# A change to a kernel

A Trainium2 kernel in raw Bass. Each change is traced through the code before it is run; then its result is given, and at the end why.

## The inputs

From the reference program:

~~~python
kernel_name = 'mk_seq_postln_d1_jaxref_r4_702da6'
_drawn_inputs = setup_inputs
def setup_inputs(seed: int=0):
    np.random.seed(seed)
    _w = jnp.asarray
    def _L0_attn_setup():
        import jax, jax.numpy as jnp
        import numpy as np
        B, T, D = (4, 512, 256)
        def ste_sign(x):
            return jax.lax.stop_gradient(jnp.sign(x) - x) + x
        key = jax.random.key(seed)
        kx, kq, kk, kv = jax.random.split(key, 4)
        return {'x': jax.random.normal(kx, (B, T, D), dtype=jnp.float32), 'bv_q': jax.random.normal(kq, (D,), dtype=jnp.float32) * 0.02, 'bv_k': jax.random.normal(kk, (D,), dtype=jnp.float32) * 0.02, 'bv_v': jax.random.normal(kv, (D,), dtype=jnp.float32) * 0.02}
    _L0_attn_in = _L0_attn_setup()
    def _L0_ffn_setup():
        import math
        import jax, jax.numpy as jnp
        import numpy as np
        CAPACITY_FACTOR = 1.25
        key = jax.random.key(seed)
        ks = jax.random.split(key, 5)
        B, S, H, F, E = (4, 1024, 256, 256, 32)
        scale_in = 1.0 / math.sqrt(H)
        scale_mid = 1.0 / math.sqrt(F)
        return {'x': jax.random.normal(ks[0], (B, S, H), dtype=jnp.float32), 'w_router': jax.random.normal(ks[1], (H, E), dtype=jnp.float32) * scale_in, 'w_gate': jax.random.normal(ks[2], (E, H, F), dtype=jnp.float32) * scale_in, 'w_up': jax.random.normal(ks[3], (E, H, F), dtype=jnp.float32) * scale_in, 'w_down': jax.random.normal(ks[4], (E, F, H), dtype=jnp.float32) * scale_mid}
    _L0_ffn_in = _L0_ffn_setup()
    _d = {'L0_attn_x': _L0_attn_in['x'], 'L0_attn_bv_q': _L0_attn_in['bv_q'], 'L0_attn_bv_k': _L0_attn_in['bv_k'], 'L0_attn_bv_v': _L0_attn_in['bv_v'], 'L0_ffn_w_router': _L0_ffn_in['w_router'], 'L0_ffn_w_gate': _L0_ffn_in['w_gate'], 'L0_ffn_w_up': _L0_ffn_in['w_up'], 'L0_ffn_w_down': _L0_ffn_in['w_down']}
    _x0 = _d['L0_attn_x']
    _d['L0_attn_x'] = jax.random.normal(jax.random.fold_in(jax.random.key(seed), 1), (4, 2048, 256), dtype=_x0.dtype)
    del _x0
    return _d
def setup_inputs(seed=0):
    import zlib
    import numpy as np
    out = dict(_drawn_inputs(seed))
    spreads = {}
    factors = {}
    for name, (base, spread) in spreads.items():
        noise = np.random.default_rng([zlib.crc32(name.encode()), seed]).standard_normal(out[name].shape)
        drawn = base * np.exp(spread * noise) if base else spread * noise
        out[name] = jnp.asarray(drawn.astype(out[name].dtype))
    for name, factor in factors.items():
        out[name] = (out[name] * factor).astype(out[name].dtype)
    return out
~~~

## The kernel

This version passes the check below. Parts that the changes do not touch are left out, as marked.

~~~python
from contextlib import ExitStack
import numpy as np
import concourse.bass as bass
from concourse import mybir
ALU = mybir.AluOpType
ACT = mybir.ActivationFunctionType
AX_X = mybir.AxisListType.X
F32 = mybir.dt.float32
F32R = mybir.dt.float32r
BF16 = mybir.dt.bfloat16
U32 = mybir.dt.uint32
P = 128
EPS = 1e-5
MASKED = -30000.0
SKIP = 65536.0
NOBODY = 1 << 20
GT = 4
GQ = GT * P
WRING = 5
SB = 4
PV = SB
SUM = {0: (4, 4), 1: (10, 13), 2: (25, 25), 3: (41, 41)}
STATS = {3: 3, 0: 7, 1: 16, 2: 26}
NORM = {3: (6, 6, 7, 7), 0: (11, 11, 12, 13), 1: (21, 22, 23, 23), 2: (29, 31, 31, 31)}
TURN = {3: 6, 0: 11, 1: 20, 2: 30}
COPY = {3: 8, 0: 16, 1: 27, 2: 33}
ROUTE = {3: 8, 0: 15, 1: 25, 2: 31}
PICK = {3: 9, 0: 19, 1: 27, 2: 34}
COUNT = {3: 9, 0: 18, 1: 27, 2: 34}
EXPS = {3: 12, 0: 20, 1: 29, 2: 38}
PLACE = {3: 12, 0: 23, 1: 31, 2: 38}
GATE = {3: (13, 16), 0: (20, 21), 1: (28, 30), 2: (38, 39)}
AHEAD = (0, 1)
SIGN = {2: 3, 3: 19, 0: 27, 1: 32}
PREP = {2: 3, 3: 16, 0: 25, 1: 34}
QUERY = {2: 6, 3: 19, 0: 30, 1: 39}
KEY = {1: (1, 4), 2: (10, 10), 3: (20, 22), 0: (37, 38)}
VHIGH = {2: 13, 3: 27, 0: 33, 1: 39}
def kernel_body(nc, x, bv_q, bv_k, bv_v, w_router, w_gate, w_up, w_down, out):
    B, T, D = x.shape
    E, _, F = w_gate.shape
    NT = B * T // P
    NG = T // GQ
    DC, FC = D // P, F // P
    N_TOK = B * T
    CAP = -(-5 * N_TOK // (4 * E))
    ROW = D + 2
    CT = -(-CAP // P)
    CFULL = CAP // P
    CREST = CAP - CFULL * P
    SLOTS = E * CAP
    ZR = 2
    assert NG == 4 and DC == 2 and FC == 2 and NT == 64 and CREST > 0 and E == 32
    STEPS = [(g, j) for g in range(NG) for j in range(GT * g + GT)]
    OFF = [0, 4, 12, 24]
    NS = len(STEPS)
    END = [OFF[g] + GT * g + GT for g in range(NG)]
    U = 4
    assert (E - 4) % U == 0
    out_rows = out.rearrange("b t d -> (b t) d")
    buf = nc.dram_tensor("expert_rows", [SLOTS, ROW], F32)
    buf_rows = buf.ap()
    with ExitStack() as ctx:
        def sb(name, shape, dt):
            return ctx.enter_context(nc.sbuf_tensor(name, shape, dt))
        def sem(name):
            return ctx.enter_context(nc.semaphore(name))
        ps = ctx.enter_context(nc.psum_tensor("ps", [P, 8, 512], F32))
        ident = sb("ident", [P, P], F32)
        identb = sb("identb", [P, P], BF16)
        tri = sb("tri", [P, P], BF16)
        onesb = sb("onesb", [P, P], BF16)
        maskb = sb("maskb", [P, P], BF16)
        iota_d = sb("iota_d", [P, GT, E], F32)
# ... lines 75 to 87 left out
        k_t = sb("k_t", [P, DC, T], BF16)
        a_buf = sb("a_buf", [P, 3 * FC * CAP], F32)
        hl_ring = sb("hl_ring", [P, 2, WRING, GQ], F32R)
        res_even = sb("res", [P, GT, D], F32)
        stats = sb("stats", [P, 2, GT, 6], F32)
        mv = sb("mv", [P, GT, 2], F32)
        small = sb("small", [P, 8, GT], F32)
        xrow = sb("xrow", [P, 2, GT, ROW], F32)
        alone = sb("alone", [P, 2, GT, D], F32)
        x1_t = sb("x1_t", [P, DC, GQ], F32)
        top = sb("top", [P, GT], F32)
        cand = sb("cand", [P, GT, E], F32)
        topd = sb("topd", [P, GT], F32)
        hot = sb("hot", [P, GT, E], BF16)
        below = sb("below", [P, GT, E], F32)
        sg = sb("sg", [P, 2, GT, E], F32)
        quot = sb("quot", [P, GT, E], F32)
        pm = sb("pm", [P, GT, E], F32)
        hots = sb("hots", [P, E], F32)
        seen = sb("seen", [P, E], BF16)
        rt = sb("rt", [P, 6, GT], F32)
        slot = sb("slot", [P, 2, GT], U32)
        raw = xall[:, 0:6 * U, :].rearrange("p (s k) f -> p s k f", k=6)
        w_h, w_l = (v_hl[:, n, 0:4 * 2, :].rearrange("p (s k) f -> p s k f", s=2) for n in range(2))
        r_flat = hl_ring[:, :, :, :].rearrange("p a r t -> p (a r t)")
        XN = DC * CAP
        x_h, x_l = (r_flat[:, n * 2 * XN:(n + 1) * 2 * XN].rearrange("p (s k t) -> p s k t", s=2, t=CAP)
                    for n in range(2))
        HN = FC * CAP
        act_s = a_buf[:, 0:HN].rearrange("p (k t) -> p k t", k=FC)
        act_h = a_buf[:, HN:3 * HN].rearrange("p (s k t) -> p s k t", s=2, t=CAP)
        xs = sb("xs", [P, U, CT, ROW], F32)
        zero = xs[:, 0, :, :].rearrange("p a w -> p (a w)")[:, 0:ZR * ROW]
        RO = CT * ROW
# ... lines 122 to 160 left out
        route_step = sem("route_step")
        hot_ready = sem("hot_ready")
        below_ready = sem("below_ready")
        sg_ready = sem("sg_ready")
        counts_done = sem("counts_done")
        pos_read = sem("pos_read")
        seen_ready = sem("seen_ready")
        gate_step = sem("gate_step")
        gate_ready = sem("gate_ready")
        slot_ready = sem("slot_ready")
# ... lines 171 to 194 left out
        os_out = [sem(f"os_out{i}") for i in range(2)]
        def atleast(eng, s, value, settle=False):
            if isinstance(value, int) and value <= 0:
                return
            if settle and not isinstance(value, int):
                value = eng.to_reg(value)
                eng.wait_ge(consts, 10)
            eng.wait_ge(s, value)
        block = ctx.enter_context(nc.Block())
        M0, M1 = 6, 7
        RN = 8
        def cols(k):
            g, j = STEPS[k]
            return g, j, max(0, j - GT * g) * P
        @block.sync
        def _(sp):
            def load_x(b, q):
                src = x[b, q * GQ:(q + 1) * GQ, :].rearrange("(i p) d -> p i d", p=P)
                sp.dma_start(xall[:, bass.ds(b * (T // P) + GT * q, GT), :], src).then_inc(x_in[q], 16)
# ... lines 214 to 225 left out
            def store_alone(G, par):
                atleast(sp, alone_ready, G + 1)
                dst = out_rows[bass.ds(G * GQ, GQ), :].rearrange("(i p) d -> p i d", p=P)
                sp.dma_start(dst, alone[:, par, :, :]).then_inc(alone_out[par], 16)
# ... lines 230 to 235 left out
            def load_raw(e, s):
                for n, w in enumerate((w_gate, w_up, w_down)):
                    sp.dma_start(raw[:, s, 2 * n:2 * n + 2, :],
                                 w[e].rearrange("(c p) f -> p c f", p=P)).then_inc(raw_in[s], 16)
            def load_xs(e, s):
                rows = buf_rows[bass.ds(e * CAP, CAP), :]
                sp.dma_start(xs[:, s, 0:CFULL, :],
                             rows[0:CFULL * P, :].rearrange("(i p) w -> p i w", p=P)).then_inc(xs_in[s], 16)
                sp.dma_start(xs[0:CREST, s, CFULL, :], rows[CFULL * P:CAP, :]).then_inc(xs_in[s], 16)
            last = (B - 1) * NG
            for s in range(U):
# ... lines 247 to 267 left out
        def _(pool):
# ... lines 269 to 274 left out
            g_.memset(identb[:, :], 0.0).then_inc(consts_step, 1)
            g_.memset(tri[:, :], 1.0).then_inc(consts_step, 1)
            g_.memset(maskb[:, :], 0.0).then_inc(consts_step, 1)
            g_.memset(onesb[:, :], 1.0).then_inc(consts, 1)
            g_.memset(mhalf[:, :], -0.5).then_inc(consts, 1)
            g_.memset(mone[:, :], -1.0).then_inc(consts, 1)
# ... lines 281 to 293 left out
            def values_signed(b, q):
                atleast(pool, x_in[q], (b + 1) * 16, settle=True)
                atleast(pool, v_ready, b * NG + q, settle=True)
                g_.tensor_tensor(v_f32, xall[:, bass.ds(b * (T // P) + GT * q, GT), :],
                                 bv_row[:, :].unsqueeze(1).broadcast_to([P, GT, D]), ALU.mult).then_inc(vs_ready, 1)
            def values_low(b, q):
                sl = slice(GT * q, GT * q + GT)
                atleast(pool, vh_ready, b * NG + q + 1, settle=True)
                g_.tensor_tensor(v_hl[:, 1, sl, :], v_f32, v_hl[:, 0, sl, :].bitcast(F32), ALU.subtract)\
                    .then_inc(v_ready, 1)
            def rstd(G, par):
# ... lines 305 to 308 left out
                var = mv[:, :, 1]
                g_.tensor_scalar(small[:, 0, :], var, EPS, None, ALU.add).then_inc(rstd_step, 1)
                g_.tensor_tensor(small[:, 6, :], mv[:, :, 0], mone[:, :], ALU.mult).then_inc(rstd_step, 1)
                atleast(pool, rstd_step, base + 2, settle=True)
                g_.tensor_tensor(small[:, 1, :], small[:, 0, :], mhalf[:, :], ALU.pow).then_inc(rstd_step, 1)
                atleast(pool, rstd_step, base + 3, settle=True)
                g_.tensor_tensor(small[:, 7, :], small[:, 6, :], small[:, 1, :], ALU.mult).then_inc(rstd_step, 1)
                g_.tensor_tensor(small[:, 2, :], var, small[:, 1, :], ALU.mult).then_inc(rstd_step, 1)
                atleast(pool, rstd_step, base + 5, settle=True)
                g_.tensor_tensor(small[:, 3, :], small[:, 2, :], small[:, 1, :], ALU.mult).then_inc(rstd_step, 1)
                atleast(pool, rstd_step, base + 6, settle=True)
                g_.tensor_scalar(small[:, 4, :], small[:, 3, :], EPS / 4, None, ALU.add).then_inc(rstd_step, 1)
                atleast(pool, rstd_step, base + 7, settle=True)
                g_.tensor_tensor(small[:, 5, :], small[:, 4, :], mhalf[:, :], ALU.pow).then_inc(rstd_step, 1)
            def rows_alone(G, half, par):
                atleast(pool, rstd_step, G * RN + RN, settle=True)
                atleast(pool, x1_ready, (G + 1) * GT, settle=True)
                atleast(pool, alone_out[par], half * 16, settle=True)
                g_.tensor_tensor(alone[:, par, :, :], xrow[:, par, :, 0:D],
                                 small[:, 5, :].unsqueeze(2).broadcast_to([P, GT, D]), ALU.mult)\
                    .then_inc(alone_ready, 1)
                g_.tensor_copy(xrow[:, par, :, D + 1].bitcast(U32), tok[:, :]).then_inc(tok_step, 1)
                atleast(pool, tok_step, G * 2 + 1, settle=True)
                g_.tensor_scalar(tok[:, :], tok[:, :], float(GQ), None, ALU.add).then_inc(tok_step, 1)
                atleast(pool, tok_step, G * 2 + 2, settle=True)
            def scatter(G, par):
                atleast(pool, gate_ready, G + 1, settle=True)
                atleast(pool, slot_ready, G + 1, settle=True)
                for i in range(GT):
                    g_.indirect_dma_start(
                        out=buf_rows, out_offset=bass.IndirectOffsetOnAxis(ap=slot[:, par, i:i + 1], axis=0),
                        in_=xrow[:, par, i, :], in_offset=None, bounds_check=SLOTS - 1,
                        oob_is_err=False).then_inc(scattered[par], 16)
            def batch(b, first, last):
                n = b * NG
                if not first:
                    rstd(n - 1, 1)
                    rows_alone(n - 1, 2 * b - 1, 1)
                rstd(n, 0)
                values_signed(b, 2)
                values_low(b, 2)
                rows_alone(n, 2 * b, 0)
                if not first:
                    scatter(n - 1, 1)
                rstd(n + 1, 1)
                values_signed(b, 3)
                if first:
                    pool.wait_ge(zero_out, 16 * (SLOTS // (P * ZR)))
                rows_alone(n + 1, 2 * b, 1)
                scatter(n, 0)
                rstd(n + 2, 0)
                values_low(b, 3)
                if not last:
                    values_signed(b + 1, 0)
                rows_alone(n + 2, 2 * b + 1, 0)
                scatter(n + 1, 1)
                if not last:
                    values_low(b + 1, 0)
                    values_signed(b + 1, 1)
                scatter(n + 2, 0)
                if not last:
                    values_low(b + 1, 1)
# ... lines 371 to 380 left out
            last = (B - 1) * NG
            def numbers(R, n):
                e, p = R * U + n, n % 2
                atleast(pool, xs_in[n % U], 32 * (R + n // U + 1), settle=True)
                if n // 2 > 1 or not isinstance(R, int) or R > 0:
                    atleast(pool, os_out[p], 16 * CT * (R * (U // 2) + n // 2 - 1), settle=True)
                for t, rows in ((slice(0, CFULL), P), (slice(CFULL, CT), CREST)):
                    g_.tensor_copy(ids[0:rows, n % U, t], xs[0:rows, n % U, t, D + 1].bitcast(U32))\
                        .then_inc(ids_half, 1)
                atleast(pool, ids_half, 2 * e + 2, settle=True)
                pool.sem_inc(ids_ready, 1)
            def second_rstd(R, n):
                e, p = R * U + n, n % 2
                atleast(pool, zmv_ready, (e + 1) * CT, settle=True)
                g_.tensor_scalar(zrs[:, p, 0, :], zmv[:, p, :, 1], EPS / 4, None, ALU.add).then_inc(zr_step, 1)
                g_.tensor_tensor(zrs[:, p, 3, :], zmv[:, p, :, 0], mone[:, 0:CT], ALU.mult).then_inc(zr_step, 1)
                atleast(pool, zr_step, 3 * e + 2, settle=True)
                g_.tensor_tensor(zrs[:, p, 1, :], zrs[:, p, 0, :], mhalf[:, 0:CT], ALU.pow)\
                    .then_inc(zr_step, 1)
                atleast(pool, zr_step, 3 * e + 3, settle=True)
                g_.tensor_tensor(zrs[:, p, 2, :], zrs[:, p, 3, :], zrs[:, p, 1, :], ALU.mult)\
                    .then_inc(zrs_ready, 1)
            def store(R, n, tiles=range(CT)):
                e, p = R * U + n, n % 2
                atleast(pool, ids_ready, e + 1, settle=True)
                for t in tiles:
                    atleast(pool, os_ready, e * CT + t + 1, settle=True)
                    rows = P if t < CFULL else CREST
                    g_.indirect_dma_start(
                        out=out_rows, out_offset=bass.IndirectOffsetOnAxis(ap=ids[0:rows, n % U, t:t + 1], axis=0),
                        in_=o_s[0:rows, p, t, :], in_offset=None, bounds_check=N_TOK - 1,
                        oob_is_err=False).then_inc(os_out[p], 16)
            rstd(last + 3, 1)
            rows_alone(last + 3, 2 * B - 1, 1)
# ... lines 415 to 417 left out
            def turn(R, n):
                if n >= 3:
                    store(R, n - 3, range(1))
                if n >= 2:
                    second_rstd(R, n - 2)
                numbers(R, n)
                if n >= 3:
                    store(R, n - 3, range(1, CT))
# ... lines 426 to 431 left out
            RL = (E - 4) // U
# ... lines 433 to 443 left out
        def _(act):
            s_ = nc.scalar
            act.wait_ge(consts, 10)
            s_.activation(spare[:, :], spare[:, :], ACT.Sigmoid).then_inc(table_ready, 1)
            act.wait_ge(small_in, 64)
            s_.activation(bsgn[:, :, :], bvec[:, :, :], ACT.Sign).then_inc(bsgn_ready, 1)
            s_.activation(bv_row[:, :], bv_row[:, :], ACT.Sign).then_inc(bsgn_ready, 1)
            act.wait_ge(bsgn_ready, 2)
            def signs(b, q):
                act.wait_ge(x_in[q], (b + 1) * 16)
                atleast(act, sgn_turned, b * NG + q)
                s_.activation(sgn[:, :, :], xall[:, bass.ds(b * (T // P) + GT * q, GT), :], ACT.Sign)\
                    .then_inc(sgn_ready, 1)
            def values_high(b, q):
                act.wait_ge(vs_ready, b * NG + q + 1)
                atleast(act, pv_done, (b - 1) * NS + OFF[3] + GT * q + GT)
                s_.activation(v_hl[:, 0, GT * q:GT * q + GT, :], v_f32, ACT.Copy).then_inc(vh_ready, 1)
            def keys(b, q, c):
                n = b * NG + q
                act.wait_ge(qt_ready, n + 1)
                s_.activation(k_t[:, c, q * GQ:(q + 1) * GQ], q_t[:, c, q * GQ:(q + 1) * GQ], ACT.Copy,
                              scale=qk_sgn[:, c:c + 1]).then_inc(kt_ready, 1)
            def weights(b, k):
                g, j, lo = cols(k)
                n = b * NS + k
                act.wait_ge(scores_ready, n + 1)
                atleast(act, pv_done, n - WRING + 1)
                s_.activation(hl_ring[:, 0, k % WRING, lo:GQ], ps[:, k % SB, lo:GQ], ACT.Sigmoid, scale=0.25)\
                    .then_inc(ah_ready, 1)
                s_.activation(ps[:, k % SB, lo:GQ], ps[:, k % SB, lo:GQ], ACT.Sigmoid, scale=0.25)\
                    .then_inc(a_ready, 1)
            def normalise(G, turn, par, tiles=range(GT)):
                act.wait_ge(rstd_step, G * RN + 4)
                atleast(act, scattered[par], turn * 16 * GT)
                for i in tiles:
                    s_.activation(xrow[:, par, i, 0:D], res[par][:, i, :], ACT.Identity,
                                  bias=small[:, 7, i:i + 1], scale=small[:, 1, i:i + 1]).then_inc(x1_ready, 1)
            def copy_x1t(G):
                act.wait_ge(x1_turned, G + 1)
                atleast(act, logits_done, G)
                for c in range(DC):
                    s_.activation(x1_t[:, c, :], ps[:, M0 + c, :], ACT.Copy).then_inc(x1t_ready, 1)
            def gates(G):
                act.wait_ge(below_ready, G + 1)
                atleast(act, gate_ready, G)
                s_.activation(sg[:, 0, :, :], below[:, :, :], ACT.Sigmoid).then_inc(sg_ready, 1)
                s_.activation(sg[:, 1, :, :], below[:, :, :], ACT.Sigmoid, scale=-1.0).then_inc(sg_ready, 1)
            def high_weights(R, n):
                e, s, p = R * U + n, n % U, n % 2
                act.wait_ge(raw_in[s], 48 * (R + n // U + 1))
                atleast(act, gu_done, FC * (e - 1))
                atleast(act, wl_ready, e - 1)
                s_.activation(w_h[:, p, :, :], raw[:, s, 0:4, :], ACT.Copy).then_inc(wh_ready, 1)
            def batch(b, first, last):
                for k in range(NS):
                    weights(b, k)
                    for g in (3, 0, 1, 2):
                        if g == 3 and first:
                            continue
                        bb = b - 1 if g == 3 else b
                        turn = 2 * b + {3: -1, 0: 0, 1: 0, 2: 1}[g]
                        for i in range(GT):
                            if k == NORM[g][i]:
                                normalise(bb * NG + g, turn, g % 2, range(i, i + 1))
                        if k == COPY[g]:
                            copy_x1t(bb * NG + g)
                        if k == EXPS[g]:
                            gates(bb * NG + g)
                    if first and k == 3:
                        values_high(0, 1)
                    for q in range(NG):
                        for c in range(DC):
                            if k == KEY[q][c] and not (q == 0 and last):
                                keys(b + 1 if q == 0 else b, q, c)
                        if q in AHEAD and last:
                            continue
                        bb = b + 1 if q in AHEAD else b
                        if k == SIGN[q]:
                            signs(bb, q)
                        if k == VHIGH[q]:
                            values_high(bb, q)
                    if last and k in (NS - 4, NS - 2):
                        act.wait_ge(pv_done, (B - 1) * NS + OFF[3] + 2 * GT)
                        high_weights(0, (k - NS + 4) // 2)
# ... lines 528 to 540 left out
            act.wait_ge(table_ready, 1)
            s_.activation(spare[:, :], spare[:, :], ACT.Silu).then_inc(table_ready, 1)
            def high_x(R, n):
                e, p = R * U + n, n % 2
                act.wait_ge(xs_turned, e + 1)
                atleast(act, gu_done, FC * (e - 1))
                atleast(act, xl_ready, e - 1)
                s_.activation(x_h[:, p, :, :], ps[:, 0:DC, 0:CAP], ACT.Copy).then_inc(xh_ready, 1)
            def silu(R, n, f):
                e = R * U + n
                act.wait_ge(gu_done, FC * e + f + 1)
                atleast(act, h_ready, FC * (e - 1) + f + 1)
                s_.activation(act_s[:, f, :], ps[:, 2 + 2 * f, 0:CAP], ACT.Silu).then_inc(silu_ready, 1)
            def second_norm(R, n):
                e, p = R * U + n, n % 2
                act.wait_ge(zrs_ready, e + 1)
                atleast(act, os_out[p], 16 * CT * (R * (U // 2) + n // 2))
                for t in range(CT):
                    rows = P if t < CFULL else CREST
                    s_.activation(o_s[0:rows, p, t, :], z[0:rows, p, t, :], ACT.Identity,
                                  bias=zrs[0:rows, p, 2, t:t + 1], scale=zrs[0:rows, p, 1, t:t + 1])\
                        .then_inc(os_ready, 1)
            def turn(R, n, ahead=True):
                if ahead and n >= 1:
                    high_weights(R, n + 1)
                silu(R, n, 0)
                if ahead:
                    high_x(R, n + 1)
                if n >= 2:
                    second_norm(R, n - 2)
                silu(R, n, 1)
# ... lines 572 to 579 left out
            RL = (E - 4) // U
# ... lines 581 to 585 left out
        def _(pe):
            mm = nc.tensor.matmul
            def keep_warm(n, bank=0, moving=q_t[:, 0, 0:GQ]):
                for _ in range(n):
                    mm(ps[:, bank, 0:moving.shape[-1]], onesb[:, :], moving, start=True, stop=True)
# ... lines 591 to 624 left out
            def turn_signs(b, q):
                n = b * NG + q
                pe.wait_ge(sgn_ready, n + 1)
                o = ps[:, M1, :].bitcast(BF16).rearrange("p (c t) -> p c t", c=DC)
                for c in range(DC):
                    for i in range(GT):
                        last = nc.tensor.transpose(o[:, c, i * P:(i + 1) * P], sgn[:, i, c * P:(c + 1) * P],
                                                   identb[:, :])
                last.then_inc(sgn_turned, 1)
            def turn_x1(G, par):
                for i in range(GT):
                    pe.wait_ge(x1_ready, G * GT + i + 1)
                    for c in range(DC):
                        last = nc.tensor.transpose(ps[:, M0 + c, i * P:(i + 1) * P],
                                                   xrow[:, par, i, c * P:(c + 1) * P], ident[:, :])
                last.then_inc(x1_turned, 1)
            def router(G):
                pe.wait_ge(x1t_ready, DC * (G + 1))
                for i in range(GT):
                    for c in range(DC):
                        last = mm(ps[:, M0, i * E:(i + 1) * E], x1_t[:, c, i * P:(i + 1) * P], w_r[:, c, :],
                                  start=(c == 0), stop=(c == DC - 1))
                last.then_inc(logits_done, 1)
            def counts(G):
                pe.wait_ge(hot_ready, G + 1)
                pe.wait_ge(seen_ready, G + 1)
                for i in range(GT):
                    o = ps[:, M0, i * E:(i + 1) * E]
                    mm(o, tri[:, :], hot[:, i, :], start=True, stop=False)
                    for h in range(i):
                        mm(o, onesb[:, :], hot[:, h, :], start=False, stop=False)
                    last = mm(o, onesb[:, :], seen[:, :], start=False, stop=True)
                last.then_inc(counts_done, 1)
            def batch(b, first, last):
                for k in range(NS):
                    if k + SB < NS:
                        scores(b, k + SB)
                    elif not last:
                        scores(b + 1, k + SB - NS)
                    values(b, k)
                    for g in (3, 0, 1, 2):
                        if g == 3 and first:
                            continue
                        G = (b - 1 if g == 3 else b) * NG + g
                        if k == TURN[g]:
                            prepared = b * NG + 2 + sum(PREP[q] < k for q in (2, 3, 0, 1))
                            if last:
                                prepared = min(prepared, B * NG)
                            atleast(pe, pos_read, G)
                            pe.wait_ge(qt_ready, prepared)
                            turn_x1(G, g % 2)
                        if k == ROUTE[g]:
                            router(G)
                        if k == COUNT[g]:
                            counts(G)
                    for q in range(NG):
                        if k == PREP[q] and not (q in AHEAD and last):
                            bb = b + 1 if q in AHEAD else b
                            atleast(pe, qt_ready, bb * NG + q)
                            turn_signs(bb, q)
# ... lines 685 to 691 left out
            for k in range(SB):
                scores(0, k)
            keep_warm(2, bank=M0)
            batch(0, True, False)
            for b in range(1, B - 1):
                batch(b, False, False)
            batch(B - 1, False, True)
            G = B * NG - 1
            pe.wait_ge(al_ready, B * NS)
            keep_warm(14)
            pe.wait_ge(pos_read, G)
            turn_x1(G, 1)
            router(G)
            keep_warm(6)
            counts(G)
            keep_warm(44)
            def turn_x(R, n):
                e, s = R * U + n, n % U
                pe.wait_ge(xs_in[s], 32 * (R + n // U + 1))
                atleast(pe, xh_ready, e)
                atleast(pe, xl_ready, e)
                for c in range(DC):
                    for t in range(CT):
                        m = P if t < CFULL else CREST
                        last = nc.tensor.transpose(ps[:, c, t * P:t * P + m], xs[0:m, s, t, c * P:(c + 1) * P],
                                                   ident[0:m, 0:m])
                last.then_inc(xs_turned, 1)
            def gate_up(R, n, f):
                e, p = R * U + n, n % 2
                if f == 0:
                    pe.wait_ge(wl_ready, e + 1)
                    pe.wait_ge(xh_ready, e + 1)
                    pe.wait_ge(xl_ready, e + 1)
                atleast(pe, h_ready, FC * (e - 1) + f + 1)
                for u in range(2):
                    o = ps[:, 2 + 2 * f + u, 0:CAP]
                    for c in range(DC):
                        wh = w_h[:, p, 2 * u + c, f * P:(f + 1) * P]
                        wl = w_l[:, p, 2 * u + c, f * P:(f + 1) * P]
                        mm(o, wh, x_h[:, p, c, :], start=(c == 0), stop=False)
                        mm(o, wh, x_l[:, p, c, :], start=False, stop=False)
                        last = mm(o, wl, x_h[:, p, c, :], start=False, stop=(c == DC - 1))
                last.then_inc(gu_done, 1)
            def down(R, n):
                e, s, p = R * U + n, n % U, n % 2
                pe.wait_ge(h_ready, FC * (e + 1))
                pe.wait_ge(raw_in[s], 48 * (R + n // U + 1))
                atleast(pe, z_step, e * CT)
                for t in range(CT):
                    m = P if t < CFULL else CREST
                    o = ps[0:m, 6 + t // 2, (t % 2) * D:(t % 2 + 1) * D]
                    for f in range(FC):
                        last = mm(o, act_h[:, p, f, t * P:t * P + m], raw[:, s, 4 + f, :], start=(f == 0),
                                  stop=(f == FC - 1))
                    last.then_inc(y_done, 1)
            def turn(R, n, ahead=True):
                gate_up(R, n, 0)
                if ahead:
                    turn_x(R, n + 1)
                if n >= 1:
                    down(R, n - 1)
                gate_up(R, n, 1)
            pe.wait_ge(below_ready, B * NG)
            pe.wait_ge(pos_read, B * NG)
            turn_x(0, 0)
            keep_warm(8, bank=M0)
            turn(0, 0)
            turn(0, 1)
            with pe.Fori(0, (E - 4) // U) as R:
                for n in range(2, 2 + U):
                    turn(R, n)
            RL = (E - 4) // U
            turn(RL, 2)
            turn(RL, 3, ahead=False)
            down(RL, 3)
        @block.vector
        def _(dve):
            v_ = nc.vector
            dve.wait_ge(bsgn_ready, 1)
            v_.tensor_tensor(qk_sgn[:, :], bsgn[:, 0, :], bsgn[:, 1, :], ALU.mult).then_inc(qksgn_ready, 1)
            v_.memset(seen[:, :], 0.0).then_inc(seen_ready, 1)
            dve.wait_ge(qksgn_ready, 1)
            dve.wait_ge(consts, 10)
            def queries(b, q):
                n = b * NG + q
                dve.wait_ge(sgn_turned, n + 1)
                o = ps[:, M1, :].bitcast(BF16).rearrange("p (c t) -> p c t", c=DC)
                v_.tensor_copy(q_t[:, :, q * GQ:(q + 1) * GQ], o).then_inc(qt_ready, 1)
            def low(b, k):
                g, j, lo = cols(k)
                n = b * NS + k
                r = k % WRING
                dve.wait_ge(ah_ready, n + 1)
                dve.wait_ge(a_ready, n + 1)
                atleast(dve, pv_done, n - WRING + 1)
                v_.tensor_tensor(hl_ring[:, 1, r, lo:GQ], ps[:, k % SB, lo:GQ],
                                 hl_ring[:, 0, r, lo:GQ].bitcast(F32), ALU.subtract).then_inc(al_ready, 1)
            def residual(G, i, done, par):
                dve.wait_ge(pv_done, done)
                atleast(dve, x1_ready, (G - 1) * GT)
                v_.tensor_tensor(res[par][:, i:i + 2, :], ps[:, PV + i // 2, :].rearrange("p (i d) -> p i d", d=D),
                                 xall[:, bass.ds(G * GT + i, 2), :], ALU.add).then_inc(res_ready, 2)
            def row_statistics(G, i, par):
                dve.wait_ge(res_ready, G * GT + i + 2)
                for t in (i, i + 1):
                    v_.bn_stats(stats[:, par, t, :], res[par][:, t, :]).then_inc(stats_step, 1)
            def statistics(G, par):
                row_statistics(G, GT - 2, par)
                dve.wait_ge(stats_step, (G + 1) * GT)
                atleast(dve, rstd_step, G * RN, settle=True)
                for i in range(GT):
                    v_.bn_aggr(mv[:, i, :], stats[:, par, i, :]).then_inc(mv_ready, 1)
            SN = 7
            def pick(G, part):
                base = G * SN
                if part == 0:
                    dve.wait_ge(logits_done, G + 1)
                    logits = ps[:, M0, 0:GT * E].rearrange("p (i e) -> p i e", e=E)
                    v_.tensor_reduce(top[:, :], logits, AX_X, ALU.max).then_inc(route_step, 1)
                    dve.wait_ge(route_step, base + 1)
                    atleast(dve, sg_ready, 2 * G)
                    v_.tensor_tensor(below[:, :, :], logits, top[:, :].unsqueeze(2).broadcast_to([P, GT, E]),
                                     ALU.subtract).then_inc(below_ready, 1)
                    return
                dve.wait_ge(below_ready, G + 1)
                v_.scalar_tensor_tensor(out=cand[:, :, :], in0=below[:, :, :], scalar=0.0, in1=iota_d[:, :, :],
                                        op0=ALU.is_equal, op1=ALU.mult).then_inc(route_step, 1)
                dve.wait_ge(route_step, base + 2)
                v_.tensor_reduce(topd[:, :], cand[:, :, :], AX_X, ALU.max).then_inc(route_step, 1)
                dve.wait_ge(route_step, base + 3)
                v_.tensor_tensor(hot[:, :, :], iota_d[:, :, :],
                                 topd[:, :].unsqueeze(2).broadcast_to([P, GT, E]), ALU.is_equal)\
                    .then_inc(hot_ready, 1)
            def place(G, par):
                base = G * SN + 3
                dve.wait_ge(counts_done, G + 1)
                v_.tensor_tensor(pm[:, :, :], hot[:, :, :],
                                 ps[:, M0, 0:GT * E].rearrange("p (i e) -> p i e", e=E), ALU.mult)\
                    .then_inc(pos_read, 1)
                v_.tensor_reduce(hots[:, :], hot[:, :, :].rearrange("p i e -> p e i"), AX_X, ALU.add)\
                    .then_inc(route_step, 1)
                dve.wait_ge(pos_read, G + 1)
                v_.tensor_reduce(rt[:, 0, :], pm[:, :, :], AX_X, ALU.add).then_inc(route_step, 1)
                dve.wait_ge(route_step, base + 1)
                v_.tensor_tensor(seen[:, :], seen[:, :], hots[:, :], ALU.add).then_inc(seen_ready, 1)
                dve.wait_ge(route_step, base + 2)
                v_.tensor_scalar(rt[:, 1, :], rt[:, 0, :], CAP + 0.5, SKIP, ALU.is_gt, ALU.mult)\
                    .then_inc(route_step, 1)
                v_.scalar_tensor_tensor(out=rt[:, 2, :], in0=topd[:, :], scalar=-float(CAP), in1=rt[:, 0, :],
                                        op0=ALU.mult, op1=ALU.add).then_inc(route_step, 1)
                dve.wait_ge(route_step, base + 4)
                v_.scalar_tensor_tensor(out=slot[:, par, :], in0=rt[:, 2, :], scalar=E * CAP - 1.0, in1=rt[:, 1, :],
                                        op0=ALU.add, op1=ALU.add).then_inc(slot_ready, 1)
            def gate(G, par, part):
                if part == 0:
                    dve.wait_ge(sg_ready, 2 * G + 2)
                    v_.reciprocal(quot[:, :, :], sg[:, 1, :, :]).then_inc(gate_step, 1)
                    dve.wait_ge(gate_step, 3 * G + 1)
                    v_.scalar_tensor_tensor(out=quot[:, :, :], in0=quot[:, :, :], scalar=2.0, in1=sg[:, 0, :, :],
                                            op0=ALU.mult, op1=ALU.mult).then_inc(gate_step, 1)
                    return
                dve.wait_ge(gate_step, 3 * G + 2)
                v_.tensor_reduce(rt[:, 3, :], quot[:, :, :], AX_X, ALU.add).then_inc(gate_step, 1)
                dve.wait_ge(gate_step, 3 * G + 3)
                v_.reciprocal(xrow[:, par, :, D], rt[:, 3, :]).then_inc(gate_ready, 1)
            def low_weights(R, n):
                e, s, p = R * U + n, n % U, n % 2
                dve.wait_ge(wh_ready, e + 1)
                v_.tensor_tensor(w_l[:, p, :, :], raw[:, s, 0:4, :], w_h[:, p, :, :].bitcast(F32),
                                 ALU.subtract).then_inc(wl_ready, 1)
            def add_pair(b, g, i):
                residual(b * NG + g, i, b * NS + END[g] - GT + i + 2, g % 2)
                if i > 0:
                    row_statistics(b * NG + g, i - 2, g % 2)
            def batch(b, first, last):
                for k in range(NS):
                    low(b, k)
                    for g in range(NG):
                        for i in (0, 2):
                            if k == SUM[g][i // 2]:
                                add_pair(b, g, i)
                            if k + NS == SUM[g][i // 2] and not first:
                                add_pair(b - 1, g, i)
                    for g in (3, 0, 1, 2):
                        if g == 3 and first:
                            continue
                        G = (b - 1 if g == 3 else b) * NG + g
                        if k == STATS[g]:
                            statistics(G, g % 2)
                        if k in (PICK[g], PICK[g] + 1):
                            pick(G, k - PICK[g])
                        if k == PLACE[g]:
                            place(G, g % 2)
                        for part in range(2):
                            if k == GATE[g][part]:
                                gate(G, g % 2, part)
                    for q in range(NG):
                        if k == QUERY[q] and not (q in AHEAD and last):
                            queries(b + 1 if q in AHEAD else b, q)
# ... lines 891 to 899 left out
            G = B * NG - 1
# ... lines 901 to 912 left out
            def low_x(R, n):
                e, p = R * U + n, n % 2
                dve.wait_ge(xh_ready, e + 1)
                atleast(dve, gu_done, FC * (e - 1))
                v_.tensor_tensor(x_l[:, p, :, :], ps[:, 0:DC, 0:CAP], x_h[:, p, :, :].bitcast(F32),
                                 ALU.subtract).then_inc(xl_ready, 1)
            def hidden(R, n, f):
                e, p = R * U + n, n % 2
                dve.wait_ge(silu_ready, FC * e + f + 1)
                atleast(dve, y_done, (e - 1) * CT)
                v_.tensor_tensor(act_h[:, p, f, :], act_s[:, f, :], ps[:, 3 + 2 * f, 0:CAP], ALU.mult)\
                    .then_inc(h_ready, 1)
            def z_statistics(e, t, rows, p):
                dve.wait_ge(z_step, e * CT + t + 1)
                v_.bn_stats(zst[0:rows, t, :], z[0:rows, p, t, :]).then_inc(zst_step, 1)
            def combine(R, n):
                e, s, p = R * U + n, n % U, n % 2
                atleast(dve, os_ready, (e - 1) * CT)
                dve.wait_ge(xs_in[s], 32 * (R + n // U + 1))
                for t in range(CT):
                    rows = P if t < CFULL else CREST
                    dve.wait_ge(y_done, e * CT + min(CT, t // 2 * 2 + 2))
                    v_.scalar_tensor_tensor(out=z[0:rows, p, t, :],
                                            in0=ps[0:rows, 6 + t // 2, (t % 2) * D:(t % 2 + 1) * D],
                                            scalar=xs[0:rows, s, t, D:D + 1], in1=xs[0:rows, s, t, 0:D],
                                            op0=ALU.mult, op1=ALU.add).then_inc(z_step, 1)
                    if t > 0:
                        z_statistics(e, t - 1, P, p)
                z_statistics(e, CT - 1, CREST, p)
                atleast(dve, zrs_ready, e - 1, settle=True)
                for t in range(CT):
                    rows = P if t < CFULL else CREST
                    atleast(dve, zst_step, e * CT + t + 1, settle=True)
                    v_.bn_aggr(zmv[0:rows, p, t, :], zst[0:rows, t, :]).then_inc(zmv_ready, 1)
            def turn(R, n, ahead=True):
                hidden(R, n, 0)
                if ahead:
                    low_x(R, n + 1)
                if ahead and n >= 1:
                    low_weights(R, n + 1)
                if n >= 1:
                    combine(R, n - 1)
                hidden(R, n, 1)
# ... lines 956 to 961 left out
            RL = (E - 4) // U
# ... lines 963 to 965 left out
_INS = ["L0_attn_x", "L0_attn_bv_q", "L0_attn_bv_k", "L0_attn_bv_v", "L0_ffn_w_router", "L0_ffn_w_gate",
        "L0_ffn_w_up", "L0_ffn_w_down"]
_OUTS = [((4, 2048, 256), "float32")]
def kernel(**inputs):
# ... lines 970 to 975 left out
    for name in _INS:
        a = _np.ascontiguousarray(inputs[name])
        arrays[f"in_{name}_dram"] = a
        args.append(nc.dram_tensor(f"in_{name}_dram", a.shape, _mybir.dt.from_np(a.dtype), kind="ExternalInput").ap())
    for i, (shape, dtype) in enumerate(_OUTS):
        dt = _mybir.dt.from_np(_np.dtype(dtype))
        args.append(nc.dram_tensor(f"out_{i}_dram", shape, dt, kind="ExternalOutput").ap())
# ... lines 983 to 987 left out
~~~

## The check

Each version is built for the chip and then run in the instruction-level simulator with its race detector on. The run must end, and the outputs must be finite and agree with the reference within bounds. A version can fail by a data race, a semaphore race, a deadlock, NaN or inf, wrong values, a read of memory that it has not written, or a refusal by the build. The simulator fills memory that was never written with NaN and refuses most reads of bytes that still belong to an earlier tile.

## Change 1, to the kernel above

~~~diff
--- before.py
+++ after.py
@@ -96,16 +96,13 @@
         alone = sb("alone", [P, 2, GT, D], F32)
         x1_t = sb("x1_t", [P, DC, GQ], F32)
         top = sb("top", [P, GT], F32)
-        cand = sb("cand", [P, GT, E], F32)
         topd = sb("topd", [P, GT], F32)
-        hot = sb("hot", [P, GT, E], BF16)
+        hot = sb("hot", [P, 2, GT + 1, E], BF16)
         below = sb("below", [P, GT, E], F32)
         sg = sb("sg", [P, 2, GT, E], F32)
         quot = sb("quot", [P, GT, E], F32)
         pm = sb("pm", [P, GT, E], F32)
-        hots = sb("hots", [P, E], F32)
-        seen = sb("seen", [P, E], BF16)
-        rt = sb("rt", [P, 6, GT], F32)
+        rt = sb("rt", [P, 2, GT], F32)
         slot = sb("slot", [P, 2, GT], U32)
         raw = xall[:, 0:6 * U, :].rearrange("p (s k) f -> p s k f", k=6)
         w_h, w_l = (v_hl[:, n, 0:4 * 2, :].rearrange("p (s k) f -> p s k f", s=2) for n in range(2))
@@ -203,6 +200,8 @@
         block = ctx.enter_context(nc.Block())
         M0, M1 = 6, 7
         RN = 8
+        logits = ps[:, M0, 0:GT * E].rearrange("p (i e) -> p i e", e=E)
+        own_pos, over = (ps[:, M0, (GT + n) * E:(GT + n) * E + GT] for n in range(2))
         def cols(k):
             g, j = STEPS[k]
             return g, j, max(0, j - GT * g) * P
@@ -648,12 +647,13 @@
             def counts(G):
                 pe.wait_ge(hot_ready, G + 1)
                 pe.wait_ge(seen_ready, G + 1)
+                rows = hot[:, G % 2, :, :]
                 for i in range(GT):
                     o = ps[:, M0, i * E:(i + 1) * E]
-                    mm(o, tri[:, :], hot[:, i, :], start=True, stop=False)
+                    mm(o, tri[:, :], rows[:, i, :], start=True, stop=False)
                     for h in range(i):
-                        mm(o, onesb[:, :], hot[:, h, :], start=False, stop=False)
-                    last = mm(o, onesb[:, :], seen[:, :], start=False, stop=True)
+                        mm(o, onesb[:, :], rows[:, h, :], start=False, stop=False)
+                    last = mm(o, onesb[:, :], rows[:, GT, :], start=False, stop=True)
                 last.then_inc(counts_done, 1)
             def batch(b, first, last):
                 for k in range(NS):
@@ -670,7 +670,7 @@
                             prepared = b * NG + 2 + sum(PREP[q] < k for q in (2, 3, 0, 1))
                             if last:
                                 prepared = min(prepared, B * NG)
-                            atleast(pe, pos_read, G)
+                            atleast(pe, slot_ready, G)
                             pe.wait_ge(qt_ready, prepared)
                             turn_x1(G, g % 2)
                         if k == ROUTE[g]:
@@ -699,7 +699,7 @@
             G = B * NG - 1
             pe.wait_ge(al_ready, B * NS)
             keep_warm(14)
-            pe.wait_ge(pos_read, G)
+            pe.wait_ge(slot_ready, G)
             turn_x1(G, 1)
             router(G)
             keep_warm(6)
@@ -751,8 +751,7 @@
                 if n >= 1:
                     down(R, n - 1)
                 gate_up(R, n, 1)
-            pe.wait_ge(below_ready, B * NG)
-            pe.wait_ge(pos_read, B * NG)
+            pe.wait_ge(slot_ready, B * NG)
             turn_x(0, 0)
             keep_warm(8, bank=M0)
             turn(0, 0)
@@ -769,7 +768,7 @@
             v_ = nc.vector
             dve.wait_ge(bsgn_ready, 1)
             v_.tensor_tensor(qk_sgn[:, :], bsgn[:, 0, :], bsgn[:, 1, :], ALU.mult).then_inc(qksgn_ready, 1)
-            v_.memset(seen[:, :], 0.0).then_inc(seen_ready, 1)
+            v_.memset(hot[:, 0, GT, :], 0.0).then_inc(seen_ready, 1)
             dve.wait_ge(qksgn_ready, 1)
             dve.wait_ge(consts, 10)
             def queries(b, q):
@@ -806,7 +805,6 @@
                 base = G * SN
                 if part == 0:
                     dve.wait_ge(logits_done, G + 1)
-                    logits = ps[:, M0, 0:GT * E].rearrange("p (i e) -> p i e", e=E)
                     v_.tensor_reduce(top[:, :], logits, AX_X, ALU.max).then_inc(route_step, 1)
                     dve.wait_ge(route_step, base + 1)
                     atleast(dve, sg_ready, 2 * G)
@@ -814,33 +812,31 @@
                                      ALU.subtract).then_inc(below_ready, 1)
                     return
                 dve.wait_ge(below_ready, G + 1)
-                v_.scalar_tensor_tensor(out=cand[:, :, :], in0=below[:, :, :], scalar=0.0, in1=iota_d[:, :, :],
-                                        op0=ALU.is_equal, op1=ALU.mult).then_inc(route_step, 1)
+                v_.tensor_tensor(logits, logits, top[:, :].unsqueeze(2).broadcast_to([P, GT, E]),
+                                 ALU.is_equal).then_inc(route_step, 1)
                 dve.wait_ge(route_step, base + 2)
-                v_.tensor_reduce(topd[:, :], cand[:, :, :], AX_X, ALU.max).then_inc(route_step, 1)
+                v_.tensor_tensor(logits, logits, iota_d[:, :, :], ALU.mult).then_inc(route_step, 1)
                 dve.wait_ge(route_step, base + 3)
-                v_.tensor_tensor(hot[:, :, :], iota_d[:, :, :],
+                v_.tensor_reduce(topd[:, :], logits, AX_X, ALU.max).then_inc(route_step, 1)
+                dve.wait_ge(route_step, base + 4)
+                v_.tensor_tensor(hot[:, G % 2, 0:GT, :], logits,
                                  topd[:, :].unsqueeze(2).broadcast_to([P, GT, E]), ALU.is_equal)\
                     .then_inc(hot_ready, 1)
             def place(G, par):
-                base = G * SN + 3
+                base = G * SN + 4
                 dve.wait_ge(counts_done, G + 1)
-                v_.tensor_tensor(pm[:, :, :], hot[:, :, :],
-                                 ps[:, M0, 0:GT * E].rearrange("p (i e) -> p i e", e=E), ALU.mult)\
-                    .then_inc(pos_read, 1)
-                v_.tensor_reduce(hots[:, :], hot[:, :, :].rearrange("p i e -> p e i"), AX_X, ALU.add)\
-                    .then_inc(route_step, 1)
+                v_.tensor_tensor(pm[:, :, :], hot[:, G % 2, 0:GT, :], logits, ALU.mult).then_inc(pos_read, 1)
+                with nc.allow_low_precision("whole numbers up to 64 are exact"):
+                    v_.tensor_reduce(hot[:, 1 - G % 2, GT, :], hot[:, G % 2, :, :].rearrange("p i e -> p e i"), AX_X,
+                                     ALU.add).then_inc(seen_ready, 1)
                 dve.wait_ge(pos_read, G + 1)
-                v_.tensor_reduce(rt[:, 0, :], pm[:, :, :], AX_X, ALU.add).then_inc(route_step, 1)
+                v_.tensor_reduce(own_pos, pm[:, :, :], AX_X, ALU.add).then_inc(route_step, 1)
                 dve.wait_ge(route_step, base + 1)
-                v_.tensor_tensor(seen[:, :], seen[:, :], hots[:, :], ALU.add).then_inc(seen_ready, 1)
-                dve.wait_ge(route_step, base + 2)
-                v_.tensor_scalar(rt[:, 1, :], rt[:, 0, :], CAP + 0.5, SKIP, ALU.is_gt, ALU.mult)\
-                    .then_inc(route_step, 1)
-                v_.scalar_tensor_tensor(out=rt[:, 2, :], in0=topd[:, :], scalar=-float(CAP), in1=rt[:, 0, :],
+                v_.tensor_scalar(over, own_pos, CAP + 0.5, SKIP, ALU.is_gt, ALU.mult).then_inc(route_step, 1)
+                v_.scalar_tensor_tensor(out=rt[:, 0, :], in0=topd[:, :], scalar=-float(CAP), in1=own_pos,
                                         op0=ALU.mult, op1=ALU.add).then_inc(route_step, 1)
-                dve.wait_ge(route_step, base + 4)
-                v_.scalar_tensor_tensor(out=slot[:, par, :], in0=rt[:, 2, :], scalar=E * CAP - 1.0, in1=rt[:, 1, :],
+                dve.wait_ge(route_step, base + 3)
+                v_.scalar_tensor_tensor(out=slot[:, par, :], in0=rt[:, 0, :], scalar=E * CAP - 1.0, in1=over,
                                         op0=ALU.add, op1=ALU.add).then_inc(slot_ready, 1)
             def gate(G, par, part):
                 if part == 0:
@@ -851,9 +847,9 @@
                                             op0=ALU.mult, op1=ALU.mult).then_inc(gate_step, 1)
                     return
                 dve.wait_ge(gate_step, 3 * G + 2)
-                v_.tensor_reduce(rt[:, 3, :], quot[:, :, :], AX_X, ALU.add).then_inc(gate_step, 1)
+                v_.tensor_reduce(rt[:, 1, :], quot[:, :, :], AX_X, ALU.add).then_inc(gate_step, 1)
                 dve.wait_ge(gate_step, 3 * G + 3)
-                v_.reciprocal(xrow[:, par, :, D], rt[:, 3, :]).then_inc(gate_ready, 1)
+                v_.reciprocal(xrow[:, par, :, D], rt[:, 1, :]).then_inc(gate_ready, 1)
             def low_weights(R, n):
                 e, s, p = R * U + n, n % U, n % 2
                 dve.wait_ge(wh_ready, e + 1)
~~~

### Trace

1. The hunks, in order.
   - Allocations: `cand`, `hots` and `seen` go. `hot` becomes [P, 2, GT+1, E] bf16. `rt` shrinks to two rows.
   - New views in bank M0=6: `logits` (columns 0:128), `own_pos` (128:132), `over` (160:164).
   - `counts`: reads `hot[:, G % 2]`, with row GT in place of `seen`.
   - PE waits before `turn_x1(G)` (in the batches and at the tail): `pos_read` becomes `slot_ready`. Before `turn_x(0, 0)`: `below_ready` and `pos_read` become `slot_ready` B*NG.
   - The DVE memset goes to `hot[:, 0, GT, :]`.
   - `pick`: part 0 uses the shared `logits`; part 1 works in place in PSUM with one more `route_step`.
   - `place`: base +4, the running count is one reduction into the other half of `hot`, and `own_pos` and `over` sit in PSUM.
   - `gate`: `rt` row 3 becomes row 1.

2. Space. `hot` grows from 256 to 640 bytes per partition. `cand` (512), `hots` (128), `seen` (64) and 64 bytes of `rt` go, so the total shrinks. PSUM is one tensor already, and columns 128:164 are inside the 512 of bank 6.

3. Does `route_step` still add up to SN = 7? `pick` part 0 gives one (base+1). Part 1 gives is_equal (base+2), mult (base+3) and reduce (base+4). `place` gives `own_pos`, `over` and `rt[:, 0, :]`, reaching base+7. For G=0 the values are 1, then 2, 3, 4, then 5, 6, 7. `place` has base 4, so it waits for 5 before reading `own_pos` and for 7 before the slot instruction. For G=1, `pick` base is 7 and `place` base is 11, waiting 12 and 14. For G=15, base is 109 and the last value is 112. Each threshold names the intended producer.

4. Are the PSUM operands legal on VectorE? The Trainium skill's PSUM page allows at most one tensor input from PSUM, 4-byte writes and element-aligned reads. Inputs are: `logits` with `top`; `logits` with `iota_d`; `logits` with `topd`; `hot` with `logits`; `topd` with `own_pos`; `rt[:, 0, :]` with `over`. Each pair has one PSUM member. The outputs in PSUM (`logits`, `own_pos`, `over`) are fp32. The [P,4,32] reduction gives [P,4], matching `own_pos`. No GpSimd instruction touches these views.

5. Does the in-place chain in `pick` race with its own engine? is_equal overwrites `logits` after `dve.wait_ge(below_ready, G + 1)`, so the subtraction's read has completed. It reads `top`, completed at base+1. The multiplication waits base+2, the reduction base+3, and the write of `hot` base+4. `gates` on ACT reads `below` in SBUF, which part 1 no longer touches at all.

6. Do the values match? `below == 0` and `logits == top` pick the same elements. The slot formula `-CAP*topd + pos + E*CAP - 1` implies `iota_d` runs from E down to 1, though its fill is left out. The masked product is then 0 off the maximum, `topd` is at least 1, and `logits == topd` holds at exactly one expert, ties included. Zeros cannot match.

7. May PE overwrite bank 6 while DVE still uses it? `counts(G)` writes columns 0:128 after `pe.wait_ge(hot_ready, G + 1)`, and `hot_ready` comes from the last DVE read of the masked logits. Every group there begins `start=True`, so DVE-written data is overwritten rather than accumulated. Between router and counts PE issues scores (banks 0-3), values (4, 5), `turn_signs` (7) and, at the tail, `keep_warm(6)` on bank 0. None is in bank 6.

8. After `counts_done`, DVE works in bank 6 through the slot instruction, longer than before. The next PE write of bank 6 is `turn_x1(G)` behind `atleast(pe, slot_ready, G)`. For G=1, `slot_ready` 1 means `place(0)` finished reading `over`. At G=15 the tail waits 15; before `turn_x(0, 0)` it waits 16, which covers `keep_warm(8, bank=M0)`. The removed `below_ready` wait is implied: `place(15)` follows `counts_done`, hence `hot_ready`, hence `below_ready`. ACT reads bank 6 only in `copy_x1t`, behind `x1_turned`, which follows the same gate. No bank collision remains.

9. Could the later signal deadlock? For G=1, PE at k=20 waits for `place(0)` on DVE at k=23. PE has already issued scores through 24 and values through 20. `low(b, 23)` needs scores 23 and, in batch 0, `pv_done` 19, both supplied. `counts(0)` was issued at k=18. The instructions from `pos_read` to `slot_ready` wait only on `pos_read` and `route_step`, both raised earlier by DVE itself. Any schedule that reached `pos_read` reaches `slot_ready` too.

10. Running count. The memset fills `hot[0, GT]` and gives `seen_ready` 1. `counts(0)` waits for 1 and reads row GT of half 0. `place(0)` sums rows 0..4 of half 0 into `hot[1, GT]`, giving 2. `counts(1)` waits for 2 and reads half 1. `place(1)` sums half 1 into `hot[0, GT]`, giving 3. By G=15 the count covers 60 tiles and the last sum 64 per partition, exact in bf16. The input rows 0:4 are written by `pick(G)` and row 4 by `place(G-1)`, so no row is unwritten.

11. Are the DVE-to-DVE accesses of row GT ordered, since the skill says a same-engine read-after-write is unsafe without a semaphore? `place(G)` reads `hot[G%2, GT]` after `counts_done` G+1. PE signals that only after waiting for `seen_ready` G+1, the completion of `place(G-1)`'s reduction. The same chain orders the write to `hot[1-G%2, GT]` after `counts(G-1)` and after the previous reduction's read. For half 0 at `pick(2)`, rows 0:4 were last read by `pm` of G=0 (`pos_read` 1 waited) and by its reduction, completed before `counts(1)`. The cycle closes through `counts_done`.

12. `pm` is rewritten by `place(G+1)` after its reduction completed (base+1 waited). `rt[:, 0, :]` and `over` are rewritten only after `slot_ready`, passed on by PE through `turn_x1` and `counts_done`. `gate` uses `rt[:, 1, :]`, a disjoint row, with unchanged `gate_step` waits. `topd` keeps its value until the next `pick`, which follows `slot_ready` by the same route.

13. Builder concerns. The bf16-output reduction is wrapped in `nc.allow_low_precision(...)`. The DVE driver loop at lines 891-899 is left out, so whether `G` is a Python integer there is not visible. A symbolic `G % 2` would equal `par`, as NG=4, so the index would be right if the builder takes it. On PE, `for b in range(1, B - 1)` makes G an integer. That is no ground for a failure.

14. Weighing. No printed line yields a race, stuck wait, illegal operand or changed value. The riskiest new access is `over` and `own_pos` in bank 6, shared with PE's transposes; `atleast(pe, slot_ready, G)` and the final `pe.wait_ge(slot_ready, B * NG)` close it. The second is row GT of `hot`, closed by `seen_ready` through `counts_done`. The remaining doubt is the unseen DVE loop and its effect on `G % 2`. The forecast is a pass.

Verdict before the run: it passes the check (chance of passing: 86 in 100).

### Result

The version passed the check.

## Why change 1 passed

A near version failed with a data race:

~~~text
PsumBankConflict: PSUM bank conflict (core 0): Activation READ(ps) and the earlier DVE READ(ps) both use PSUM bank 6, partitions 0-31, and nothing orders them: the earlier instruction is DVE instruction #52 and engine Activation is only synchronized with DVE instructions through #51.
Prior Instruction I-6773 : DVE TensorReduce wait:S[route_step]>=2 out=[dt.float32@topd_set:[[4, 128], [1, 4]]] in=[dt.float32@ps_set+3328:[[4096, 128], [32, 4], [1, 32]]] op=AluOpType.max axis=AxisListType.X  update:S[route_step]++1
[cut]
~~~

From that version to this one (the hunks that bear on the fault; 5 others are left out):

~~~diff
--- before.py
+++ after.py
@@ -99,5 +99,6 @@
         topd = sb("topd", [P, GT], F32)
         hot = sb("hot", [P, 2, GT + 1, E], BF16)
-        sg_minus = sb("sg_minus", [P, GT, E], F32)
+        below = sb("below", [P, GT, E], F32)
+        sg = sb("sg", [P, 2, GT, E], F32)
         quot = sb("quot", [P, GT, E], F32)
         pm = sb("pm", [P, GT, E], F32)
@@ -200,9 +201,6 @@
         M0, M1 = 6, 7
         RN = 8
-        SN = 6
-        def by_expert(n):
-            return ps[:, M0, n * GT * E:(n + 1) * GT * E].rearrange("p (i e) -> p i e", e=E)
-        logits, pos, cand = by_expert(0), by_expert(1), by_expert(2)
-        own_pos, over = (ps[:, M0, 3 * GT * E + n * GT:3 * GT * E + (n + 1) * GT] for n in range(2))
+        logits = ps[:, M0, 0:GT * E].rearrange("p (i e) -> p i e", e=E)
+        own_pos, over = (ps[:, M0, (GT + n) * E:(GT + n) * E + GT] for n in range(2))
         def cols(k):
             g, j = STEPS[k]
@@ -486,8 +484,8 @@
                     s_.activation(x1_t[:, c, :], ps[:, M0 + c, :], ACT.Copy).then_inc(x1t_ready, 1)
             def gates(G):
-                act.wait_ge(route_step, G * SN + 2)
+                act.wait_ge(below_ready, G + 1)
                 atleast(act, gate_ready, G)
-                s_.activation(sg_minus[:, :, :], logits, ACT.Sigmoid, scale=-1.0).then_inc(sg_ready, 1)
-                s_.activation(logits, logits, ACT.Sigmoid).then_inc(sg_ready, 1)
+                s_.activation(sg[:, 0, :, :], below[:, :, :], ACT.Sigmoid).then_inc(sg_ready, 1)
+                s_.activation(sg[:, 1, :, :], below[:, :, :], ACT.Sigmoid, scale=-1.0).then_inc(sg_ready, 1)
             def high_weights(R, n):
                 e, s, p = R * U + n, n % U, n % 2
@@ -811,20 +808,23 @@
                     v_.tensor_reduce(top[:, :], logits, AX_X, ALU.max).then_inc(route_step, 1)
                     dve.wait_ge(route_step, base + 1)
-                    v_.tensor_tensor(logits, logits, top[:, :].unsqueeze(2).broadcast_to([P, GT, E]),
+                    atleast(dve, sg_ready, 2 * G)
+                    v_.tensor_tensor(below[:, :, :], logits, top[:, :].unsqueeze(2).broadcast_to([P, GT, E]),
                                      ALU.subtract).then_inc(below_ready, 1)
                     return
                 dve.wait_ge(below_ready, G + 1)
-                v_.scalar_tensor_tensor(out=cand, in0=logits, scalar=0.0, in1=iota_d[:, :, :],
-                                        op0=ALU.is_equal, op1=ALU.mult).then_inc(route_step, 1)
+                v_.tensor_tensor(logits, logits, top[:, :].unsqueeze(2).broadcast_to([P, GT, E]),
+                                 ALU.is_equal).then_inc(route_step, 1)
                 dve.wait_ge(route_step, base + 2)
-                v_.tensor_reduce(topd[:, :], cand, AX_X, ALU.max).then_inc(route_step, 1)
+                v_.tensor_tensor(logits, logits, iota_d[:, :, :], ALU.mult).then_inc(route_step, 1)
                 dve.wait_ge(route_step, base + 3)
-                v_.tensor_tensor(hot[:, G % 2, 0:GT, :], cand,
+                v_.tensor_reduce(topd[:, :], logits, AX_X, ALU.max).then_inc(route_step, 1)
+                dve.wait_ge(route_step, base + 4)
+                v_.tensor_tensor(hot[:, G % 2, 0:GT, :], logits,
                                  topd[:, :].unsqueeze(2).broadcast_to([P, GT, E]), ALU.is_equal)\
                     .then_inc(hot_ready, 1)
             def place(G, par):
-                base = G * SN + 3
+                base = G * SN + 4
                 dve.wait_ge(counts_done, G + 1)
-                v_.tensor_tensor(pm[:, :, :], hot[:, G % 2, 0:GT, :], pos, ALU.mult).then_inc(pos_read, 1)
+                v_.tensor_tensor(pm[:, :, :], hot[:, G % 2, 0:GT, :], logits, ALU.mult).then_inc(pos_read, 1)
                 with nc.allow_low_precision("whole numbers up to 64 are exact"):
                     v_.tensor_reduce(hot[:, 1 - G % 2, GT, :], hot[:, G % 2, :, :].rearrange("p i e -> p e i"), AX_X,
~~~

The easiest place to break is PSUM bank 6 during `pick` part 1. DVE now runs is_equal, the `iota_d` product, the `topd` reduction and the `hot` comparison there, and nothing orders ACT's `gates(G)` against those four. It needs no such order, because `act.wait_ge(below_ready, G + 1)` is followed by two activations that read `below[:, :, :]`, in SBUF.

The near version lacked that copy. Its `gates` waited for `route_step` at `G * SN + 2` and then read `logits` in bank 6. That count covers DVE's instructions only through the write of `cand`. The next DVE instruction, the reduction into `topd`, had no order with ACT. The message names it: TensorReduce, wait `route_step` >= 2, output `topd_set`, input at `ps_set+3328`. That is 6*512 + 256, the start of `cand`. ACT was synchronized through #51 only, and the reduction is #52. The two reads touch different columns, yet share a bank and quadrant. The rule comes from the message and the skill's PSUM page, which counts reads against reads as collisions.

On the other sides, `atleast(pe, slot_ready, G)` keeps PE out of bank 6 until `own_pos` and `over` are read. ACT's own read of the bank, in `copy_x1t`, comes before `logits_done`, for which `pick` waits.

On a chip. No chip run of this version is shown, and a pass in the simulator leaves that open.

The trace in hindsight. The forecast was right. Step 5 decided it: "`gates` on ACT reads `below` in SBUF" is the fact that separates this version from the near one. Step 14 ranked PE against `own_pos` and `over` as riskiest; the near run shows the ACT side failing, and step 5 had closed that.

Step 3 says "For G=15, base is 109" without naming which base. That is the base of `place`; the base of `pick`, `G * SN`, is 15*7 = 105. The last value, 112, is right.

Step 6 inferred the fill of `iota_d`, and step 7 relied on the banks of `scores` and `values`; the lines that set them are left out, though the printed readers `ps[:, k % SB, lo:GQ]` and `ps[:, PV + i // 2, :]` support those banks. Step 13 left the type of `G` in the DVE loop open. The result settles that the build accepts `G % 2` and that the values agree.

To carry over. When a chain of VectorE work moves into a PSUM bank, check every ScalarE access to that bank, reads included, against each instruction of the chain. A wait that covers only the chain's first step leaves the later ones open.
